# A change to a kernel

A Trainium2 kernel in raw Bass. Each change is traced through the code before it is run; then its result is given, and at the end why.

## The inputs

From the reference program:

~~~python
kernel_name = 'mk_early_fusion_embed_d1_tok_img768_r4_eb2b1b'
~~~

The reference program's inputs, by name, type and shape:

~~~text
x: float32 [16, 2, 128, 128]
x_txt: int32 [16, 128]
L0_tok_proj_w: float32 [192, 512]
L0_tok_proj_b: float32 [192]
L0_tok_pos_emb: float32 [1, 64, 192]
L0_txt_emb: float32 [50257, 192]
L0_attn_g1: float32 [192]
L0_attn_b1: float32 [192]
L0_attn_in_proj_w: float32 [768, 192]
L0_attn_conv_w: float32 [384, 4]
L0_attn_conv_b: float32 [384]
L0_attn_x_proj_w: float32 [44, 384]
L0_attn_dt_proj_w: float32 [384, 12]
L0_attn_dt_proj_b: float32 [384]
L0_attn_A_log: float32 [384, 16]
L0_attn_A_b_log: float32 [384, 16]
L0_attn_Dskip: float32 [384]
L0_attn_out_proj_w: float32 [192, 384]
L0_attn_g2: float32 [192]
L0_attn_b2: float32 [192]
L0_attn_fc1_w: float32 [384, 192]
L0_attn_fc1_b: float32 [384]
L0_attn_fc2_w: float32 [192, 384]
L0_attn_fc2_b: float32 [192]
L0_ffn_weights_in: float32 [21, 192]
L0_ffn_weights_out: float32 [21, 192]
~~~

## The kernel

This version passes the check below. Parts that the changes do not touch are left out, as marked.

~~~python
from contextlib import ExitStack
import concourse.bass as bass
from concourse import mybir
F32 = mybir.dt.float32
BF16 = mybir.dt.bfloat16
I32 = mybir.dt.int32
ALU = mybir.AluOpType
ACT = mybir.ActivationFunctionType
AX = mybir.AxisListType
NSEQ, LIMG, LTXT = 16, 64, 128
L = LIMG + LTXT
DIM, INNER, STATE, RANK = 192, 384, 16, 12
HALF = DIM // 2
CH = INNER // 128
XD = 2 * STATE + RANK
PER = 2
COLS = PER * L
BLOCKS = NSEQ // PER
TILES = 3
PATCH = 16
FEAT = 2 * PATCH * PATCH
FK = FEAT // 128
TAPS = 4
UNITS = CH * 2 * 16
QUADS = UNITS // 4
NODES = 21
EPS = 1e-5
RING_W, RING_H, RING_A = 3, 12, 4
PRE_USES, POST_USES = 26, 15
MOVES = 12 * 16
XH, CONV_F, GATE, CONV_B, XPROJ_F, XPROJ_B, DT_F, REP_F, REP_B, DT_B = 0, 3, 6, 9, 12, 13, 14, 17, 19, 21
OUTP, NORM_T, FC1, FC2, FFF_T, LOGITS, COEF_T, FFF_OUT = 0, 2, 4, 7, 9, 11, 12, 13
PRE_AT = [(0, 2), (3, 2), (6, 2),
          (9, 4), (14, 4), (19, 4),
          (24, 2), (27, 2), (30, 2),
          (34, 4), (39, 4), (44, 4),
          (49, 3), (54, 3),
          (58, 1), (60, 1), (62, 1),
          (65, 1), (67, 1), (69, 1), (71, 1),
          (74, 1), (76, 1), (78, 1)]
PRE_TAKEN = {at + n: u for u, (at, n) in enumerate(PRE_AT)}
PRE1_AT = (81, 84)
SILU_AT = {33: (0, True), 50: (1, False)}
SOFT_EXP, SOFT_LN = (64, 80), (66, 82)
SOFT_V = ((67, 69, 70, 71), (83, 85, 86, 87))
SPLIT_HI, SPLIT_REST = ((71, 72), (87, 88)), ((73, 74), (89, 90))
SPLIT_MID, SPLIT_LO = ((74, 75), (90, 91)), ((76, 77), (92, 93))
POST_AT = [(12, 2), (18, 1), (28, 1), (31, 1), (36, 2), (39, 2), (42, 2), (57, 2), (61, 1), (70, 1), (73, 1),
           (77, 1), (84, 1), (88, 1), (91, 1)]
POST_TAKEN = {14: 0, 20: 1, 30: 2, 32: 3, 38: 4, 41: 5, 44: 6, 60: 7, 63: 8, 72: 9, 75: 10, 78: 11, 86: 12, 89: 13, 92: 14}
GELU_AT, WALK_AT = 54, 80
NORM0_AT, NORM1_AT = (21, 25), (64, 67)
LN_AT = (16, 24, 38)
TAKE_AT = {5: 2, 37: 0, 69: 1}
def build(nc, A, out):
    ctx = ExitStack()
    with ctx:
        def sb(name, shape, dt=F32):
            return ctx.enter_context(nc.sbuf_tensor(name, shape, dt))
        def sem(name):
            return ctx.enter_context(nc.semaphore(name))
        ident = sb("ident", [128, 128])
        sel_spread = sb("sel_spread", [96, 4, 128], BF16)
        sel_sum = sb("sel_sum", [128, 4, 32])
        sel_rep = sb("sel_rep", [XD, 2, 128])
        w_in = sb("w_in", [HALF, 2, 2 * INNER])
        w_x = sb("w_x", [128, CH, XD])
        w_dt = sb("w_dt", [XD, INNER])
        w_out = sb("w_out", [128, CH, DIM])
        w_fc1 = sb("w_fc1", [HALF, 2, INNER])
        w_fc2 = sb("w_fc2", [128, CH, DIM])
        w_fin = sb("w_fin", [HALF, 2, NODES])
        w_fout = sb("w_fout", [NODES, DIM])
        taps = sb("taps", [128, CH, TAPS])
        diag_tap = sb("diag_tap", [128, CH, TAPS, 128])
        diag_skip = sb("diag_skip", [128, CH, 128])
        chan = sb("chan", [128, 4, CH])
        gains = sb("gains", [HALF, 4, 2])
        fc2_bias = sb("fc2_bias", [128, DIM])
        a_log = sb("a_log", [128, 2, 48])
        mhalf = sb("mhalf", [128, TILES])
        h0 = sb("h0", [128, BLOCKS * TILES * DIM])
        nrm = sb("nrm", [128, TILES, DIM])
        x1T = sb("x1T", [HALF, 2, COLS])
        xh = sb("xh", [128, CH, COLS])
        t_e = sb("t_e", [128, CH, COLS])
        t_u = sb("t_u", [128, CH, COLS])
        t_l = sb("t_l", [128, CH, COLS])
        xc = sb("xc", [128, 2, 2, CH, COLS])
        gate = sb("gate", [128, 2, CH, COLS])
        xdbl = sb("xdbl", [XD, 2, COLS])
        parts = sb("parts", [128, 2, 3, CH * COLS], BF16)
        spread = sb("spread", [128, 2, 2, CH, 4 * COLS], BF16)
        rep = sb("rep", [128, 2, 2, 2, COLS])
        decay = sb("decay", [128, RING_A, COLS + 1])
        hring = sb("hring", [128, RING_H, COLS])
        yz = sb("yz", [128, CH, COLS])
        hh = sb("hh", [128, TILES, DIM])
        h1 = sb("h1", [128, TILES, DIM])
        pnrm = sb("pnrm", [128, TILES, DIM])
        pT = sb("pT", [HALF, 2, COLS])
        gl = sb("gl", [128, CH, COLS])
        st = sb("st", [128, TILES, 6])
        mean0 = sb("mean0", [128, BLOCKS * TILES])
# ... lines 105 to 113 left out
        act_l = sb("act_l", [128, TILES, NODES])
        go_r = sb("go_r", [128, 2, TILES, NODES])
        go_l = sb("go_l", [128, 2, TILES, NODES])
        tree = sb("tree", [128, 2, TILES, NODES])
        tsum = sb("tsum", [128, 2, TILES])
        coefT = gl[0:NODES, 0, :]
        best = sb("best", [128, NSEQ])
        besti = sb("besti", [128, 2, NSEQ], I32)
        flag = sb("flag", [128, NSEQ])
        tok = sb("tok", [128, NSEQ], I32)
        boff = sb("boff", [128, NSEQ], I32)
        early = spread[:, :, :, :, :].rearrange("p a b c x -> p (a b c x)").bitcast(F32)
        shifted, plain, eq, run = (early[:, i * 2048:(i + 1) * 2048] for i in range(4))
        hflat = hring[:, :, :].rearrange("p a b -> p (a b)")
        patches = hflat[:, 0:FK * 1024].rearrange("p (k t) -> p k t", k=FK)
        pflat = parts[:, :, :, :].rearrange("p a b c -> p (a b c)").bitcast(F32)
        w_tok = pflat[:, 0:FK * DIM].rearrange("p (k d) -> p k d", k=FK)
        pos = pflat[:, 768:768 + DIM]
        tok_bias = pflat[:, 960:960 + DIM]
        jrow = pflat[:, 1152:1152 + LTXT]
        ps = ctx.enter_context(nc.psum_tensor("ps", [128, 8, 512], F32))
        DT = [ps[:, i, 0:COLS] for i in (0, 1)]
        BU = [ps[:, i, 0:COLS] for i in (2, 3, 4)]
        Y, PRE, POST = (ps[:, i, 0:COLS] for i in (5, 6, 7))
        S = {n: sem(n) for n in (
            "txt_loaded", "img_loaded", "w_loaded", "best_ready", "keyT_ready", "rosa_idx", "ids_lo",
            "ids_hi", "emb_lo", "emb_hi", "text_masked", "img_ready", "img_taken", "img_done", "consts_set",
            "key_ready", "exp_a", "a_ready", "diag_ready", "pro",
            "dt_filled", "bu_filled", "decay_ready", "bu_ready", "state_ready", "prod_ready", "reduced",
            "y_taken", "pre_full", "pre_free", "post_full", "post_free",
            "ln0_ve", "ln0_rs", "ln1_ve", "ln1_rs", "x1_ready", "pre_v",
            "soft_e", "soft_l", "dt_ready", "hi_ready", "rest_ready", "mid_ready", "lo_ready",
            "hh_ve", "hh_rs", "m_ready", "h1_ve", "h1_rs", "v_ready", "post_v", "act_ready", "coef_ready",
            "soft_v", "hh_u", "mean_kept", "hh_b", "h1_sum", "tree_v", "sent_f_dt", "sent_f_dtu", "sent_b_dt", "sent_b_dtu",
            "out_sent", "silu_done", "gelu_done")}
        SENT = (("sent_f_dt", "sent_f_dtu"), ("sent_b_dt", "sent_b_dtu"))
        def at_least(eng, name, k, per, more):
            if isinstance(k, int) and k * per + more <= 0:
                return
            eng.wait_ge(S[name], k * per + more)
        def tile(k, t):
            return h0[:, bass.ds((k * TILES + t) * DIM, DIM)]
        def cols_of(a, t):
            if t < PER:
                return a[:, t * L + LIMG:(t + 1) * L]
            return a.rearrange("p (b l) -> p b l", b=PER)[:, :, 0:LIMG]
        def unit(n):
            return n // 32, n // 16 % 2, n % 16 // 4, n % 4
        sel_raw = t_u[0:96, :, :].rearrange("p c x -> p (c x)")[:, 0:4 * 128]
        WLOADS = [(sel_raw, "c_spread"), (sel_sum[:, :, :], "c_sum"), (sel_rep[:, :, :], "c_rep"),
                  (w_in[:, :, :], "w_in"), (w_x[:, :, :], "w_x"), (w_dt[:, :], "w_dt"), (w_out[:, :, :], "w_out"),
                  (w_fc1[:, :, :], "w_fc1"), (w_fc2[:, :, :], "w_fc2"), (w_fin[:, :, :], "w_fin"),
                  (w_fout[:, :], "w_fout"), (taps[:, :, :], "taps"), (chan[:, :, :], "chan"),
                  (gains[:, :, :], "gains"), (fc2_bias[:, :], "fc2_bias"), (a_log[:, :, :], "a_log")]
        block = ctx.enter_context(nc.Block())
        @block.sync
        def _(sp):
            xpad = A["x_pad"]
            sp.dma_start(shifted.rearrange("p (b i) -> p b i", b=NSEQ).bitcast(I32),
                         bass.AP(xpad.tensor, 0, [[1, 128], [2 * LTXT, NSEQ], [1, LTXT]])).then_inc(S["txt_loaded"], 16)
            sp.dma_start(plain.rearrange("p (b i) -> p b i", b=NSEQ).bitcast(I32),
                         bass.AP(xpad.tensor, LTXT, [[0, 128], [2 * LTXT, NSEQ], [1, LTXT]])).then_inc(S["txt_loaded"], 16)
            sp.dma_start(jrow, A["c_jrow"]).then_inc(S["txt_loaded"], 16)
            sp.dma_start(ident[:, :], A["c_ident"]).then_inc(S["txt_loaded"], 16)
            sp.dma_start(boff[:, :], A["c_boff"]).then_inc(S["txt_loaded"], 16)
            sp.dma_start(w_tok, A["w_tok"]).then_inc(S["img_loaded"], 16)
            sp.dma_start(pos, A["pos"]).then_inc(S["img_loaded"], 16)
            sp.dma_start(tok_bias, A["tok_bias"]).then_inc(S["img_loaded"], 16)
            sp.dma_start(patches, A["patches"]).then_inc(S["img_loaded"], 16)
            for dst, name in WLOADS:
                sp.dma_start(dst, A[name]).then_inc(S["w_loaded"], 16)
            def send_parts(kk, dr, i):
                at_least(sp, "lo_ready", kk, 4, 2 * dr + i + 1)
                at_least(sp, "bu_filled", kk, UNITS, -16 * (1 - dr))
                v = parts[:, i, :, :].rearrange("p s (c x) -> p s c x", c=CH)
                for s in range(3):
                    for q in range(4):
                        sp.dma_start(spread[32 * s:32 * s + 32, i, dr, :, q * COLS:(q + 1) * COLS],
                                     v[32 * q:32 * q + 32, s, :, :]).then_inc(S[SENT[dr][i]], 16)
            def store(kk):
                at_least(sp, "post_free", kk, POST_USES, POST_USES)
                for b in range(PER):
                    sp.dma_start(out[bass.ds(kk * PER + b, 1), LIMG:L, :].rearrange("b l d -> (b l) d"),
                                 h1[:, b, :]).then_inc(S["out_sent"], 16)
                    sp.dma_start(out[bass.ds(kk * PER + b, 1), 0:LIMG, :].rearrange("b l d -> (b l) d"),
                                 h1[b * LIMG:(b + 1) * LIMG, 2, :]).then_inc(S["out_sent"], 16)
            for dr in range(2):
                for i in range(2):
                    send_parts(0, dr, i)
            def body(k, pre, post):
                if pre:
                    for dr in range(2):
                        for i in range(2):
                            send_parts(k + 1, dr, i)
                if post:
                    store(k - 1)
# ... lines 210 to 216 left out
            store(7)
            sp.wait_ge(S["out_sent"], BLOCKS * 64)
        @block.gpsimd
        def _(pool):
            g = nc.gpsimd
            g.memset(mhalf[:, :], -0.5).then_inc(S["consts_set"], 1)
            pool.wait_ge(S["rosa_idx"], 1)
            for b in range(NSEQ):
                g.indirect_dma_start(tok[:, b:b + 1], None, A["x_ids"],
                                     bass.IndirectOffsetOnAxis(besti[:, 1, b:b + 1], 0))\
                    .then_inc(S["ids_lo" if b < PER else "ids_hi"], 16)
            for b in range(NSEQ):
                if b == 0:
                    pool.wait_ge(S["ids_lo"], 16 * PER)
                if b == PER:
                    pool.wait_ge(S["ids_hi"], 16 * (NSEQ - PER))
                t = b // PER * TILES + b % PER
                g.indirect_dma_start(h0[:, t * DIM:(t + 1) * DIM], None, A["emb"],
                                     bass.IndirectOffsetOnAxis(tok[:, b:b + 1], 0))\
                    .then_inc(S["emb_lo" if b < PER else "emb_hi"], 16)
            def power(var, res, kk, ready, done, per=1):
                at_least(pool, ready, kk, 1, 1)
                g.tensor_tensor(res, var, mhalf[:, :], ALU.pow).then_inc(S[done], 1)
            def pre1(kk, step):
                if step == 0:
                    power(ve[:, :], rs0[:, bass.ds(kk * TILES, TILES)], kk, "ln0_ve", "ln0_rs")
                else:
                    power(ve[:, :], rs1[:, :], kk, "ln1_ve", "ln1_rs")
            def prod(k, par, n):
                c, dr, j, q = unit(n)
                at_least(pool, "state_ready", k, UNITS, n + 1)
                h = hring[:, n % RING_H, :]
                g.tensor_tensor(h, h, rep[:, par, dr, 1, :], ALU.mult).then_inc(S["prod_ready"], 1)
            def body(k, par, pre2, pre1_, post):
                for n in range(UNITS):
                    prod(k, par, n)
                    if pre1_ and n in LN_AT[:2]:
                        pre1(k + 2, LN_AT.index(n))
                    if post and n == NORM0_AT[0]:
                        power(pve[:, :], prs[:, :], k - 1, "hh_ve", "hh_rs")
                    if post and n == NORM1_AT[0]:
                        power(pve[:, :], prs[:, :], k - 1, "h1_ve", "h1_rs")
            pool.wait_ge(S["consts_set"], 1)
            pre1(0, 0)
            pre1(0, 1)
            pre1(1, 0)
            pre1(1, 1)
            body(0, 0, True, True, False)
            with pool.Fori(0, 2) as it:
                body(it * 2 + 1, 1, True, True, True)
                body(it * 2 + 2, 0, True, True, True)
            body(5, 1, True, True, True)
            body(6, 0, True, False, True)
            body(7, 1, False, False, True)
            power(pve[:, :], prs[:, :], 7, "hh_ve", "hh_rs")
            power(pve[:, :], prs[:, :], 7, "h1_ve", "h1_rs")
        @block.scalar
        def _(act):
            a = nc.scalar.activation
            act.wait_ge(S["exp_a"], 1)
            a(a_log[:, :, :], a_log[:, :, :], ACT.Exp).then_inc(S["a_ready"], 1)
            def full(name, kk, per, i):
                at_least(act, name, kk, per, i + 1)
            def pre1(kk, half):
                full("pre_full", kk, PRE_USES, half)
                a(x1T[:, half, :], PRE[0:HALF, :], ACT.Identity, scale=gains[:, 0, half:half + 1],
                  bias=gains[:, 1, half:half + 1]).then_inc(S["pre_free"], 1)
            def pre2(kk, par, u):
# ... lines 285 to 307 left out
                else:
                    dr, which = divmod(u - REP_F, 2)
                    if u == REP_F:
                        at_least(act, "prod_ready", kk, UNITS, -UNITS)
                    a(rep[:, par, dr, which, :], PRE, ACT.Identity).then_inc(S["pre_free"], 1)
            def silu(kk, par, dr, with_gate):
                at_least(act, "pre_free", kk, PRE_USES, 2 + (CONV_B if dr == 0 else XPROJ_F))
                if with_gate:
                    a(gate[:, par, :, :], gate[:, par, :, :], ACT.Silu)
                a(xc[:, par, dr, :, :], xc[:, par, dr, :, :], ACT.Silu).then_inc(S["silu_done"], 1)
            def soft_exp(kk, dr):
                at_least(act, "pre_free", kk, PRE_USES, 2 + CH + (DT_F, DT_B)[dr])
                a(t_e[:, :, :], t_e[:, :, :], ACT.Exp, scale=-1.0).then_inc(S["soft_e"], 1)
            def soft_ln(kk, dr):
                at_least(act, "soft_e", kk, 2, dr + 1)
                at_least(act, "lo_ready", kk, 4, 2 * dr)
                a(t_u[:, :, :], t_e[:, :, :], ACT.Identity, bias=1.0)
                a(t_l[:, :, :], t_e[:, :, :], ACT.Ln, bias=1.0).then_inc(S["soft_l"], 1)
            def split_hi(kk, dr, i):
                at_least(act, "dt_ready", kk, 4, 2 * dr + i + 1)
                at_least(act, SENT[1 - dr][i], kk, MOVES, (dr - 1) * MOVES + dr * MOVES)
                a(parts[:, i, 0, :], (xh, t_e)[i][:, :, :].rearrange("p c x -> p (c x)"), ACT.Identity)\
                    .then_inc(S["hi_ready"], 1)
            def split_mid(kk, dr, i):
                at_least(act, "rest_ready", kk, 4, 2 * dr + i + 1)
                a(parts[:, i, 1, :], (t_u, t_l)[i][:, :, :].rearrange("p c x -> p (c x)"), ACT.Identity)\
                    .then_inc(S["mid_ready"], 1)
            def gelu(kk):
                at_least(act, "post_free", kk, POST_USES, FC2)
                a(gl[:, :, :], gl[:, :, :], ACT.Gelu).then_inc(S["gelu_done"], 1)
            def post(kk, u):
                if u in (NORM_T, NORM_T + 1):
                    full("post_full", kk, POST_USES, u)
                    half = u - NORM_T
                    a(pT[:, half, :], POST[0:HALF, :], ACT.Identity, scale=gains[:, 2, half:half + 1],
                      bias=gains[:, 3, half:half + 1]).then_inc(S["post_free"], 1)
                elif FC1 <= u < FC2:
                    full("post_full", kk, POST_USES, u)
                    c = u - FC1
                    a(gl[:, c, :], POST, ACT.Identity, bias=chan[:, 3, c:c + 1]).then_inc(S["post_free"], 1)
                elif u in (FFF_T, FFF_T + 1):
                    full("post_full", kk, POST_USES, u)
                    a(pT[:, u - FFF_T, :], POST[0:HALF, :], ACT.Identity).then_inc(S["post_free"], 1)
                elif u == LOGITS:
                    full("post_full", kk, POST_USES, u)
                    a(act_l[:, :, :].rearrange("p t n -> p (t n)"), POST[:, 0:TILES * NODES], ACT.Gelu)\
                        .then_inc(S["act_ready"], 1)
                elif u == COEF_T:
                    full("post_full", kk, POST_USES, u)
                    a(coefT, POST[0:NODES, :], ACT.Identity).then_inc(S["post_free"], 1)
            def decay_of(k, n):
                c, dr, j, q = unit(n)
                at_least(act, "dt_filled", k, UNITS, n + 1)
                at_least(act, "state_ready", k, UNITS, n - RING_A + 1)
                g = c * 16 + q * 4 + j
                lo = 1 if dr == 0 else 0
                src = DT[n % 2].rearrange("p (b l) -> p b l", b=PER)[:, :, lo:lo + L - 1]
                dst = decay[:, n % RING_A, 1:COLS + 1].rearrange("p (b l) -> p b l", b=PER)[:, :, 0:L - 1]
                a(dst, src, ACT.Exp, scale=a_log[:, dr, g:g + 1]).then_inc(S["decay_ready"], 1)
            def body(k, par, pre, pre1_, post_):
                for n in range(UNITS):
                    decay_of(k, n)
                    if pre:
                        if n in PRE_TAKEN:
                            pre2(k + 1, 1 - par, PRE_TAKEN[n])
                        if n in SILU_AT:
                            silu(k + 1, 1 - par, *SILU_AT[n])
                        for dr in range(2):
                            if n == SOFT_EXP[dr]:
                                soft_exp(k + 1, dr)
                            if n == SOFT_LN[dr]:
                                soft_ln(k + 1, dr)
                            if n in SPLIT_HI[dr]:
                                split_hi(k + 1, dr, SPLIT_HI[dr].index(n))
                            if n in SPLIT_MID[dr]:
                                split_mid(k + 1, dr, SPLIT_MID[dr].index(n))
                    if pre1_ and n - 2 in PRE1_AT:
                        pre1(k + 2, PRE1_AT.index(n - 2))
                    if post_ and n in POST_TAKEN:
                        post(k - 1, POST_TAKEN[n])
                    if post_ and n == GELU_AT:
                        gelu(k - 1)
# ... lines 390 to 419 left out
        def _(pe):
            mm = nc.tensor.matmul
            def pre_bank(kk, i):
                at_least(pe, "pre_free", kk, PRE_USES, i)
            def post_bank(kk, i):
                at_least(pe, "post_free", kk, POST_USES, i)
            def turn(bank, src, half, full):
                for t in range(TILES):
                    i = nc.tensor.transpose(cols_of(bank[0:HALF, :], t), src[:, t, half * HALF:(half + 1) * HALF],
                                            ident[:, :])
                i.then_inc(S[full], 1)
            def pre1(kk, half):
                if half == 0:
                    at_least(pe, "x1_ready", kk, 1, 1)
                pre_bank(kk, half)
                turn(PRE, nrm, half, "pre_full")
            def conv(dr, c, s):
                o, i = (slice(s, L), slice(0, L - s)) if dr == 0 else (slice(0, L - s), slice(s, L))
                return mm(PRE.rearrange("p (b l) -> p b l", b=PER)[:, :, o], diag_tap[:, c, TAPS - 1 - s, :],
                          xh[:, c, :].rearrange("p (b l) -> p b l", b=PER)[:, :, i],
                          start=(s == 0), stop=(s == TAPS - 1))
            def pre2(kk, par, u, s):
# ... lines 442 to 444 left out
                if u < CONV_F or GATE <= u < CONV_B:
                    e = u if u < CONV_F else CH + u - GATE
                    last = mm(PRE, w_in[:, s, e * 128:(e + 1) * 128], x1T[:, s, :], start=(s == 0), stop=(s == 1))
                elif u < GATE:
                    last = conv(0, u - CONV_F, s)
                elif u < XPROJ_F:
                    last = conv(1, u - CONV_B, s)
                elif u < DT_F:
                    dr = u - XPROJ_F
                    if s == 0:
                        at_least(pe, "silu_done", kk, 2, dr + 1)
                    last = mm(PRE[0:XD, :], w_x[:, s, :], xc[:, par, dr, s, :], start=(s == 0), stop=(s == CH - 1))
                elif u < REP_F or u >= DT_B:
                    dr, c = (0, u - DT_F) if u < REP_F else (1, u - DT_B)
                    last = mm(PRE, w_dt[:, c * 128:(c + 1) * 128], xdbl[:, dr, :], start=True, stop=True)
                else:
                    dr, which = divmod(u - REP_F, 2)
                    last = mm(PRE, sel_rep[:, which, :], xdbl[:, dr, :], start=True, stop=True)
                if s == steps - 1:
                    last.then_inc(S["pre_full"], 1)
            def by_token(col, width, t, terms):
                for b in range(1 if t < PER else PER):
                    rows, at = (slice(0, 128), t * L + LIMG) if t < PER else (slice(b * LIMG, (b + 1) * LIMG), b * L)
                    for i, (x, w) in enumerate(terms):
                        last = mm(ps[rows, 7, col:col + width], x[:, at:at + rows.stop - rows.start], w,
                                  start=(i == 0), stop=(i == len(terms) - 1), tile_position=(0, rows.start))
                return last
            def tokens(src, w, s, t):
                return by_token(s * DIM, DIM, t, [(src[:, c, :], w[:, c, :]) for c in range(CH)])
            def post(kk, u, s):
                if u in (OUTP, OUTP + 1):
                    if s == 0:
                        at_least(pe, "y_taken", kk, CH, CH)
                        post_bank(kk, u)
                    last = tokens(yz, w_out, s, s if u == OUTP else 2)
                    if s == POST_AT[u][1] - 1:
                        last.then_inc(S["post_full"], 1)
                elif u in (NORM_T, NORM_T + 1):
                    at_least(pe, "m_ready", kk, 1, 1)
                    post_bank(kk, u)
                    turn(POST, pnrm, u - NORM_T, "post_full")
                elif FC1 <= u < FC2:
                    if s == 0:
                        post_bank(kk, u)
                    c = u - FC1
                    last = mm(POST, w_fc1[:, s, c * 128:(c + 1) * 128], pT[:, s, :], start=(s == 0), stop=(s == 1))
                    if s == 1:
                        last.then_inc(S["post_full"], 1)
                elif u in (FC2, FC2 + 1):
                    if s == 0:
                        at_least(pe, "gelu_done", kk, 1, 1)
                        post_bank(kk, u)
                    last = tokens(gl, w_fc2, s, s if u == FC2 else 2)
                    if s == POST_AT[u][1] - 1:
                        last.then_inc(S["post_full"], 1)
                elif u in (FFF_T, FFF_T + 1):
                    at_least(pe, "v_ready", kk, 1, 1)
                    post_bank(kk, u)
                    turn(POST, pnrm, u - FFF_T, "post_full")
                elif u == LOGITS:
                    post_bank(kk, u)
                    for t in range(TILES):
                        last = by_token(t * NODES, NODES, t, [(pT[:, i, :], w_fin[:, i, :]) for i in range(2)])
                    last.then_inc(S["post_full"], 1)
                elif u == COEF_T:
                    at_least(pe, "coef_ready", kk, 1, 1)
                    post_bank(kk, u)
                    for t in range(TILES):
                        last = nc.tensor.transpose(ps[0:NODES, 7, t * 128:(t + 1) * 128], tree[:, 1, t, :], ident[:, :])
                    last.then_inc(S["post_full"], 1)
                else:
                    post_bank(kk, u)
                    for o, t in enumerate((0, 1) if u == FFF_OUT else (2,)):
                        last = mm(ps[:, 7, o * DIM:(o + 1) * DIM], coefT[:, t * 128:(t + 1) * 128], w_fout[:, :],
                                  start=True, stop=True)
                    last.then_inc(S["post_full"], 1)
            def spread_of(k, n):
                c, dr, j, q = unit(n)
                if n in (0, 16):
                    for i in range(2):
                        at_least(pe, SENT[dr][i], k, MOVES, MOVES)
                at_least(pe, "decay_ready", k, UNITS, n - 1)
                mm(DT[n % 2], sel_spread[:, j, :], spread[0:96, 0, dr, c, q * COLS:(q + 1) * COLS],
                   start=True, stop=True).then_inc(S["dt_filled"], 1)
                at_least(pe, "bu_ready", k, UNITS, n - RING_W + 1)
                mm(BU[n % RING_W], sel_spread[:, j, :], spread[0:96, 1, dr, c, q * COLS:(q + 1) * COLS],
                   start=True, stop=True).then_inc(S["bu_filled"], 1)
            def reduce(k, par, quad):
                c, dr, j, _ = unit(4 * quad)
                if quad % 8 == 0:
                    at_least(pe, "y_taken", k, CH, c)
                    for d in range(2):
                        mm(Y, diag_skip[:, c, :], xc[:, par, d, c, :], start=(d == 0), stop=False)
                at_least(pe, "prod_ready", k, UNITS, 4 * quad + 4)
                for q in range(4):
                    last = mm(ps[32 * q:32 * q + 32, 5, 0:COLS], sel_sum[:, j, :], hring[:, (4 * quad + q) % RING_H, :],
                              start=False, stop=(quad % 8 == 7), tile_position=(0, 32 * q))
                last.then_inc(S["reduced"], 1)
            def body(k, par, pre, pre1_, post_):
                for n in range(UNITS):
                    spread_of(k, n)
                    if n % 4 == 1:
                        q = n // 4
                        if q >= 2:
                            reduce(k, par, q - 2)
                        elif not (isinstance(k, int) and k == 0):
                            reduce(k - 1, 1 - par, QUADS - 2 + q)
                    if pre:
                        for u, (at, steps) in enumerate(PRE_AT):
                            if at <= n < at + steps:
                                pre2(k + 1, 1 - par, u, n - at)
                    if pre1_ and n in PRE1_AT:
                        pre1(k + 2, PRE1_AT.index(n))
                    if post_:
                        for u, (at, steps) in enumerate(POST_AT):
                            if at <= n < at + steps:
                                post(k - 1, u, n - at)
            pe.wait_ge(S["txt_loaded"], 5 * 16)
            pe.wait_ge(S["key_ready"], 1)
            for b in range(NSEQ):
                last = nc.tensor.transpose(ps[:, b // 4, b % 4 * 128:(b % 4 + 1) * 128], run[:, b * 128:(b + 1) * 128],
                                           ident[:, :])
            last.then_inc(S["keyT_ready"], 1)
            pe.wait_ge(S["img_loaded"], 4 * 16)
            for k in range(BLOCKS):
                if k >= 2:
                    pe.wait_ge(S["img_taken"], k - 1)
                for f in range(FK):
                    last = mm(ps[:, 4 + k % 2, 0:DIM], patches[:, f, k * 128:(k + 1) * 128], w_tok[:, f, :],
                              start=(f == 0), stop=(f == FK - 1))
                last.then_inc(S["img_ready"], 1)
            pe.wait_ge(S["w_loaded"], 16 * len(WLOADS))
            pe.wait_ge(S["diag_ready"], 1)
            pre1(0, 0)
            pre1(0, 1)
            for u in range(24):
                for s in range(PRE_AT[u][1]):
                    pre2(0, 0, u, s)
            pre1(1, 0)
            pre1(1, 1)
            pe.wait_ge(S["img_taken"], BLOCKS)
            body(0, 0, True, True, False)
            with pe.Fori(0, 2) as it:
                body(it * 2 + 1, 1, True, True, True)
                body(it * 2 + 2, 0, True, True, True)
            body(5, 1, True, True, True)
            body(6, 0, True, False, True)
            body(7, 1, False, False, True)
            reduce(7, 1, QUADS - 2)
            reduce(7, 1, QUADS - 1)
            for u in range(POST_USES):
                for s in range(POST_AT[u][1]):
                    post(7, u, s)
        @block.vector
        def _(dve):
            v = nc.vector
            class Steps:
                def __init__(self, name, per):
                    self.name, self.per, self.n = name, per, 0
                def done(self, ins, kk):
                    self.n += 1
                    ins.then_inc(S[self.name], 1)
                    dve.wait_ge(S[self.name], kk * self.per + self.n)
# ... lines 608 to 619 left out
            v.tensor_scalar(a_log[:, :, :], a_log[:, :, :], 80.0, None, ALU.min).then_inc(S["exp_a"], 1)
            v.tensor_copy(sel_spread[:, :, :].rearrange("p j m -> p (j m)"), sel_raw)
            for c in range(CH):
                for k in range(TAPS):
# ... lines 624 to 626 left out
            v.tensor_scalar(a_log[:, :, :], a_log[:, :, :], -1.0, None, ALU.mult).then_inc(S["diag_ready"], 1)
            dve.wait_ge(S["keyT_ready"], 1)
            once.done(v.tensor_reduce(best[:, :], ps[:, 0:4, :].rearrange("p a (b j) -> p (a b) j", j=128), AX.X,
                                      ALU.max), 0)
            v.tensor_scalar(flag[:, :], best[:, :], 128.0, None, ALU.is_ge)
# ... lines 632 to 636 left out
            for k in range(BLOCKS):
                dve.wait_ge(S["img_ready"], k + 1)
                v.tensor_tensor(tile(k, 2), ps[:, 4 + k % 2, 0:DIM], pos, ALU.add).then_inc(S["img_taken"], 1)
            dve.wait_ge(S["img_taken"], BLOCKS)
            def mask_text(b0, b1):
                for b in range(b0, b1):
                    x = tile(b // PER, b % PER)
                    last = v.tensor_scalar(x, x, flag[:, b:b + 1], None, ALU.mult)
                last.then_inc(S["text_masked"], 1)
            PRE_V = 5
            def after(sem_name, value):
                dve.wait_ge(S[sem_name], value)
                v.memset(pad[:, :], 0.0)
            def pre1(kk, step):
                if step == 0:
                    for t in range(TILES):
                        last = v.bn_stats(st[:, t, :], tile(kk, t))
                    last.then_inc(S["pre_v"], 1)
                    after("pre_v", kk * PRE_V + 1)
                    for t in range(TILES):
                        last = v.bn_aggr(mv1[:, :, t], st[:, t, :])
                    last.then_inc(S["pre_v"], 1)
                    dve.wait_ge(S["pre_v"], kk * PRE_V + 2)
                    v.tensor_copy(mean0[:, bass.ds(kk * TILES, TILES)], mv1[:, 0, :]).then_inc(S["mean_kept"], 1)
                    v.tensor_scalar(ve[:, :], mv1[:, 1, :], EPS, None, ALU.add).then_inc(S["ln0_ve"], 1)
                elif step == 1:
                    at_least(dve, "ln0_rs", kk, 1, 1)
                    at_least(dve, "mean_kept", kk, 1, 1)
                    at_least(dve, "pre_full", kk, PRE_USES, -PRE_USES + 2)
                    for t in range(TILES):
                        last = v.tensor_scalar(nrm[:, t, :], tile(kk, t), mean0[:, bass.ds(kk * TILES + t, 1)],
                                               rs0[:, bass.ds(kk * TILES + t, 1)], ALU.subtract, ALU.mult)
                    last.then_inc(S["pre_v"], 1)
                    dve.wait_ge(S["pre_v"], kk * PRE_V + 3)
                    for t in range(TILES):
                        last = v.bn_stats(st[:, t, :], nrm[:, t, :])
                    last.then_inc(S["pre_v"], 1)
                    after("pre_v", kk * PRE_V + 4)
                    for t in range(TILES):
                        last = v.bn_aggr(mv1[:, :, t], st[:, t, :])
                    last.then_inc(S["pre_v"], 1)
                    dve.wait_ge(S["pre_v"], kk * PRE_V + 5)
                    v.tensor_scalar(ve[:, :], mv1[:, 1, :], EPS, None, ALU.add).then_inc(S["ln1_ve"], 1)
                else:
                    at_least(dve, "ln1_rs", kk, 1, 1)
                    for t in range(TILES):
                        last = v.tensor_scalar(nrm[:, t, :], nrm[:, t, :], mv1[:, 0, t:t + 1], rs1[:, t:t + 1],
                                               ALU.subtract, ALU.mult)
                    last.then_inc(S["x1_ready"], 1)
            def flat(x):
                return x[:, :, :].rearrange("p c x -> p (c x)")
            def soft(kk, par, dr, step):
# ... lines 689 to 693 left out
                elif step == 1:
                    dve.wait_ge(S["soft_v"], base + 1)
                    v.tensor_tensor(flat(t_l), flat(t_l), flat(t_u), ALU.subtract).then_inc(S["soft_v"], 1)
                elif step == 2:
                    dve.wait_ge(S["soft_v"], base + 2)
# ... lines 699 to 703 left out
            def rest(kk, dr, i):
                at_least(dve, "hi_ready", kk, 4, 2 * dr + i + 1)
                v.tensor_tensor(flat((t_u, t_l)[i]), flat((xh, t_e)[i]), parts[:, i, 0, :], ALU.subtract)\
                    .then_inc(S["rest_ready"], 1)
            def low(kk, dr, i):
                at_least(dve, "mid_ready", kk, 4, 2 * dr + i + 1)
                v.tensor_tensor(parts[:, i, 2, :], flat((t_u, t_l)[i]), parts[:, i, 1, :], ALU.subtract)\
                    .then_inc(S["lo_ready"], 1)
            def take_y(k, par, c):
                at_least(dve, "reduced", k, QUADS, 8 * c + 8)
                if c == 0:
                    at_least(dve, "post_full", k, POST_USES, OUTP + 2 - POST_USES)
                v.tensor_tensor(yz[:, c, :], Y, gate[:, par, c, :], ALU.mult).then_inc(S["y_taken"], 1)
            POST_V = 5
            def two(x, u, first):
                return x[:, 0:2, :] if u == first else x[:, 2:3, :]
            def bank(u, first):
                n = 2 if u == first else 1
                return ps[:, 7, 0:n * DIM].rearrange("p (t d) -> p t d", d=DIM)
            def post(kk, u):
                if u in (OUTP, OUTP + 1):
                    at_least(dve, "post_full", kk, POST_USES, u + 1)
                    tiles = (0, 1) if u == OUTP else (2,)
                    for t in tiles:
                        last = v.tensor_scalar(hh[:, t, :], tile(kk, t), mean0[:, bass.ds(kk * TILES + t, 1)],
                                               rs0[:, bass.ds(kk * TILES + t, 1)], ALU.subtract, ALU.mult)
                    last.then_inc(S["hh_u"], 1)
                    dve.wait_ge(S["hh_u"], kk * 2 + u + 1)
                    x = two(hh, u, OUTP)
                    v.tensor_tensor(x, bank(u, OUTP), x, ALU.add).then_inc(S["post_free"], 1)
                elif u in (FC2, FC2 + 1):
                    at_least(dve, "post_full", kk, POST_USES, u + 1)
                    at_least(dve, "out_sent", kk, 64, 0)
                    x = two(h1, u, FC2)
                    v.tensor_tensor(x, bank(u, FC2), two(hh, u, FC2), ALU.add).then_inc(S["post_free"], 1)
                    dve.wait_ge(S["post_free"], kk * POST_USES + u + 1)
                    n = 2 if u == FC2 else 1
                    t = 0 if u == FC2 else 2
                    v.tensor_tensor(x, x, h0[:, bass.ds((kk * TILES + t) * DIM, n * DIM)]
                                    .rearrange("p (t d) -> p t d", d=DIM), ALU.add).then_inc(S["h1_sum"], 1)
                elif u in (FFF_OUT, FFF_OUT + 1):
                    at_least(dve, "post_full", kk, POST_USES, u + 1)
                    x = two(h1, u, FFF_OUT)
                    v.tensor_tensor(x, bank(u, FFF_OUT), x, ALU.add).then_inc(S["post_free"], 1)
# ... lines 748 to 776 left out
            TREE_V = 11
# ... lines 778 to 789 left out
                def level(n0, n1):
                    m = tree[:, 0:1, :, n0:n1].broadcast_to([128, 2, TILES, n1 - n0])
                    for off, go in ((1, go_l), (2, go_r)):
                        last = v.tensor_tensor(tree[:, :, :, 2 * n0 + off:2 * n1 + off - 1:2], m, go[:, :, :, n0:n1],
                                               ALU.mult)
                    s.done(last, kk)
# ... lines 796 to 806 left out
            def times_b(k, par, n):
                c, dr, j, q = unit(n)
                at_least(dve, "bu_filled", k, UNITS, n + 1)
                if n in (0, 16):
                    at_least(dve, "pre_free", k, PRE_USES, 2 + REP_F + 2 * dr + 2)
                if n % 4 == 0:
                    at_least(dve, "reduced", k, QUADS, n // 4 - 2)
                v.tensor_tensor(hring[:, n % RING_H, :], BU[n % RING_W], rep[:, par, dr, 0, :], ALU.mult)\
                    .then_inc(S["bu_ready"], 1)
            def scan(k, n):
                c, dr, j, q = unit(n)
                at_least(dve, "decay_ready", k, UNITS, n + 1)
                at_least(dve, "bu_ready", k, UNITS, n + 1)
                way = slice(None, None, 1 if dr == 0 else -1)
                h = hring[:, n % RING_H, :][:, way]
                v.tensor_tensor_scan(h, decay[:, n % RING_A, dr:dr + COLS][:, way], h, 0.0, ALU.mult, ALU.add)\
                    .then_inc(S["state_ready"], 1)
            def body(k, par, pre, pre1_, post_):
                for n in range(UNITS):
                    times_b(k, par, n)
                    if n:
                        scan(k, n - 1)
                    elif not (isinstance(k, int) and k == 0):
                        scan(k - 1, UNITS - 1)
                    if n in TAKE_AT:
                        c = TAKE_AT[n]
                        if c < CH - 1:
                            take_y(k, par, c)
                        elif not (isinstance(k, int) and k == 0):
                            take_y(k - 1, 1 - par, c)
                    if pre:
                        for dr in range(2):
                            if n in SOFT_V[dr]:
                                soft(k + 1, 1 - par, dr, SOFT_V[dr].index(n))
                            if n in SPLIT_REST[dr]:
                                rest(k + 1, dr, SPLIT_REST[dr].index(n))
                            if n in SPLIT_LO[dr]:
                                low(k + 1, dr, SPLIT_LO[dr].index(n))
                    if pre1_ and n in LN_AT:
                        pre1(k + 2, LN_AT.index(n))
                    if post_:
                        if n in POST_TAKEN:
                            post(k - 1, POST_TAKEN[n])
                        for which, at in enumerate((NORM0_AT, NORM1_AT)):
                            if n in at:
                                post_norm(k - 1, which, at.index(n))
                        if n == WALK_AT:
                            walk(k - 1)
            dve.wait_ge(S["emb_lo"], 16 * PER)
            mask_text(0, PER)
            dve.wait_ge(S["text_masked"], 1)
            for step in range(3):
                pre1(0, step)
            dve.wait_ge(S["emb_hi"], 16 * (NSEQ - PER))
            mask_text(PER, NSEQ)
            dve.wait_ge(S["text_masked"], 2)
            for dr in range(2):
# ... lines 864 to 872 left out
            with dve.Fori(0, 2) as it:
                body(it * 2 + 1, 1, True, True, True)
                body(it * 2 + 2, 0, True, True, True)
            body(5, 1, True, True, True)
            body(6, 0, True, False, True)
            body(7, 1, False, False, True)
            scan(7, UNITS - 1)
            take_y(7, 1, CH - 1)
            post(7, OUTP)
            post(7, OUTP + 1)
            post_norm(7, 0, 0)
            post_norm(7, 0, 1)
            post(7, FC2)
            post(7, FC2 + 1)
            post_norm(7, 1, 0)
            post_norm(7, 1, 1)
            walk(7)
            post(7, FFF_OUT)
            post(7, FFF_OUT + 1)
def constants():
    import numpy as np
    spread = np.zeros((3, 32, 4, STATE, 8), np.float32)
    total = np.zeros((STATE, 8, 4, 32), np.float32)
    for j in range(4):
        for d in range(8):
            spread[:, 8 * j + d, j, :, d] = 1
            total[:, d, j, 8 * j + d] = 1
    rep = np.zeros((XD, 2, STATE, 8), np.float32)
    for n in range(STATE):
        rep[n, 0, n, :] = 1
        rep[STATE + n, 1, n, :] = 1
    pos = np.arange(LTXT)
    return {
        "c_spread": spread.reshape(96, 4 * 128), "c_sum": total.reshape(128, 4, 32),
        "c_rep": rep.reshape(XD, 2, 128), "c_ident": np.eye(128, dtype=np.float32),
        "c_jrow": (pos[:, None] + pos[None, :] - 128).astype(np.float32),
        "c_boff": np.tile(np.arange(NSEQ) * LTXT + 1, (128, 1)).astype(np.int32),
    }
def kernel(x, x_txt, L0_tok_proj_w, L0_tok_proj_b, L0_tok_pos_emb, L0_txt_emb, L0_attn_g1, L0_attn_b1,
           L0_attn_in_proj_w, L0_attn_conv_w, L0_attn_conv_b, L0_attn_x_proj_w, L0_attn_dt_proj_w, L0_attn_dt_proj_b,
           L0_attn_A_log, L0_attn_A_b_log, L0_attn_Dskip, L0_attn_out_proj_w, L0_attn_g2, L0_attn_b2, L0_attn_fc1_w,
           L0_attn_fc1_b, L0_attn_fc2_w, L0_attn_fc2_b, L0_ffn_weights_in, L0_ffn_weights_out):
    import concourse.bacc as bacc
    import numpy as np
    from concourse.bass_utils import run_bass_kernel_spmd
    def chunks(w, n):
        w = np.asarray(w)
        return w.reshape(n, w.shape[0] // n, *w.shape[1:]).swapaxes(0, 1)
    side = 128 // PATCH
    px = np.asarray(x).reshape(NSEQ, 2, side, PATCH, side, PATCH).transpose(0, 1, 2, 4, 3, 5)
    px = px.reshape(NSEQ * LIMG, FEAT).T
    ids = np.asarray(x_txt)
    xw = np.asarray(L0_attn_x_proj_w)
    xw = np.concatenate([xw[RANK:], xw[:RANK]])
    dtw = np.zeros((XD, INNER), np.float32)
    dtw[2 * STATE:] = np.asarray(L0_attn_dt_proj_w).T
    spread_a = lambda a: np.asarray(a).reshape(48, 8, STATE).transpose(2, 1, 0).reshape(128, 48)
    arrays = {
        "patches": chunks(px, FK), "w_tok": chunks(np.asarray(L0_tok_proj_w).T, FK),
        "pos": np.tile(np.asarray(L0_tok_pos_emb)[0], (PER, 1)),
        "tok_bias": np.tile(np.asarray(L0_tok_proj_b), (128, 1)),
        "x_pad": np.concatenate([np.full_like(ids, -1), ids], 1), "x_ids": ids.reshape(-1, 1),
        "emb": np.asarray(L0_txt_emb),
        "w_in": chunks(np.asarray(L0_attn_in_proj_w).T, 2), "w_x": chunks(xw.T, CH), "w_dt": dtw,
# ... lines 937 to 941 left out
        "fc2_bias": np.tile(np.asarray(L0_attn_fc2_b), (128, 1)),
# ... lines 943 to 947 left out
    for name, a in arrays.items():
        given[f"in_{name}"] = a = np.ascontiguousarray(a)
        aps[name] = nc.dram_tensor(f"in_{name}", a.shape, mybir.dt.from_np(a.dtype), kind="ExternalInput").ap()
    out = nc.dram_tensor("out_0", (NSEQ, L, DIM), F32, kind="ExternalOutput").ap()
# ... lines 952 to 955 left out
~~~

## The check

Each version is built for the chip and then run in the instruction-level simulator with its race detector on. The run must end, and the outputs must be finite and agree with the reference within bounds. A version can fail by a data race, a semaphore race, a deadlock, NaN or inf, wrong values, a read of memory that it has not written, or a refusal by the build. The simulator fills memory that was never written with NaN and refuses most reads of bytes that still belong to an earlier tile.

## Change 1, to the kernel above

~~~diff
--- before.py
+++ after.py
@@ -25,7 +25,7 @@
 QUADS = UNITS // 4
 NODES = 21
 EPS = 1e-5
-RING_W, RING_H, RING_A = 3, 12, 4
+RING_D, RING_W, RING_H, RING_A = 3, 2, 12, 4
 PRE_USES, POST_USES = 26, 15
 MOVES = 12 * 16
 XH, CONV_F, GATE, CONV_B, XPROJ_F, XPROJ_B, DT_F, REP_F, REP_B, DT_B = 0, 3, 6, 9, 12, 13, 14, 17, 19, 21
@@ -132,8 +132,8 @@
         tok_bias = pflat[:, 960:960 + DIM]
         jrow = pflat[:, 1152:1152 + LTXT]
         ps = ctx.enter_context(nc.psum_tensor("ps", [128, 8, 512], F32))
-        DT = [ps[:, i, 0:COLS] for i in (0, 1)]
-        BU = [ps[:, i, 0:COLS] for i in (2, 3, 4)]
+        DT = [ps[:, i, 0:COLS] for i in range(RING_D)]
+        BU = [ps[:, RING_D + i, 0:COLS] for i in range(RING_W)]
         Y, PRE, POST = (ps[:, i, 0:COLS] for i in (5, 6, 7))
         S = {n: sem(n) for n in (
             "txt_loaded", "img_loaded", "w_loaded", "best_ready", "keyT_ready", "rosa_idx", "ids_lo",
@@ -361,7 +361,7 @@
                 at_least(act, "state_ready", k, UNITS, n - RING_A + 1)
                 g = c * 16 + q * 4 + j
                 lo = 1 if dr == 0 else 0
-                src = DT[n % 2].rearrange("p (b l) -> p b l", b=PER)[:, :, lo:lo + L - 1]
+                src = DT[n % RING_D].rearrange("p (b l) -> p b l", b=PER)[:, :, lo:lo + L - 1]
                 dst = decay[:, n % RING_A, 1:COLS + 1].rearrange("p (b l) -> p b l", b=PER)[:, :, 0:L - 1]
                 a(dst, src, ACT.Exp, scale=a_log[:, dr, g:g + 1]).then_inc(S["decay_ready"], 1)
             def body(k, par, pre, pre1_, post_):
@@ -523,12 +523,12 @@
                 if n in (0, 16):
                     for i in range(2):
                         at_least(pe, SENT[dr][i], k, MOVES, MOVES)
-                at_least(pe, "decay_ready", k, UNITS, n - 1)
-                mm(DT[n % 2], sel_spread[:, j, :], spread[0:96, 0, dr, c, q * COLS:(q + 1) * COLS],
-                   start=True, stop=True).then_inc(S["dt_filled"], 1)
                 at_least(pe, "bu_ready", k, UNITS, n - RING_W + 1)
                 mm(BU[n % RING_W], sel_spread[:, j, :], spread[0:96, 1, dr, c, q * COLS:(q + 1) * COLS],
                    start=True, stop=True).then_inc(S["bu_filled"], 1)
+                at_least(pe, "decay_ready", k, UNITS, n - RING_D + 1)
+                mm(DT[n % RING_D], sel_spread[:, j, :], spread[0:96, 0, dr, c, q * COLS:(q + 1) * COLS],
+                   start=True, stop=True).then_inc(S["dt_filled"], 1)
             def reduce(k, par, quad):
                 c, dr, j, _ = unit(4 * quad)
                 if quad % 8 == 0:
~~~

### Trace

1. Hunks in order.
 - Constants: `RING_D` = 3 appears and `RING_W` falls from 3 to 2; `RING_H` 12 and `RING_A` 4 stay.
 - PSUM: `DT` becomes banks 0, 1, 2 and `BU` becomes banks 3, 4.
 - `decay_of`: the source is `DT[n % RING_D]`.
 - `spread_of`: the BU matmul with its `bu_ready` wait now precedes the DT matmul; the DT wait becomes `decay_ready` at `n - RING_D + 1`. Semaphores touched are `bu_ready`, `bu_filled`, `decay_ready` and `dt_filled`; the operands read are `spread[0:96, 1, ...]` and `spread[0:96, 0, ...]`.

2. Bank map: 3 DT banks plus 2 BU banks give 0 to 4, and `Y, PRE, POST` keep 5, 6, 7. A 384-column fp32 output takes 1536 bytes of a 2048-byte bank. Every `DT` use is indexed by `RING_D`, and every `BU` use, `times_b` included, by `RING_W`. UNITS = 3*2*16 = 96 divides by both 3 and 2, so slots line up across blocks.

3. DT reuse. In block 0, n=0, 1, 2 give values -2, -1, 0 and skip the wait. At n=3 the wait is 1, so decay 0 has read bank 0. At n=50 it is 48, so decay 47 has finished with slot 2. At n=95 it is 93, so decay 92 is done, also slot 2. For k=1, n=0 the wait is 94, covering unit 93 of the block before, slot 0. This ring is closed by `decay_ready`.

4. BU reuse. At n=2 the wait is 1, so times_b 0 has read bank 3. At n=50 it is 49, covering unit 48 in the same slot; at n=95 it is 94, covering unit 93. The prologue also uses banks 0 to 5, but `pe.wait_ge(S["img_taken"], BLOCKS)` stands before `body(0, ...)`, and the DVE makes those increments after its `keyT_ready` reduction, which `once.done` waits for.

5. Does the shorter BU ring deadlock? PE at n needs times_b(n-2), which the DVE reaches after scan(n-4). That scan needs decay n-4, hence DT n-4, already issued. times_b(4m) needs m-2 reductions, the last issued at PE iteration 4m-3. `take_y` at n=37 needs reduce 7, issued at PE iteration 37, whose BU wait is only times_b(35). At n=5 the carried-over reduction is at PE iteration 5, needing times_b(3). No cycle shows in the printed lines.

6. What did the old order in `spread_of` supply to others? The SP queue refills `spread` in `send_parts`, for both i=0 (read by DT) and i=1 (read by BU). Its guard on the readers is `at_least(sp, "bu_filled", kk, UNITS, -16 * (1 - dr))`; no `dt_filled` wait is there. Formerly BU n followed DT n on PE. The Trainium skill's TensorE page says matmuls start and complete in program order, so `bu_filled` then covered the DT read as well. Now BU n comes first.

7. Numbers for the first refill, `send_parts(1, 0, 0)`, during block 0. The guard values are `lo_ready` >= 5 and `bu_filled` >= 80. `lo_ready` 5 comes from `low(1, 0, 0)` at DVE n=76, so it can be met before unit 79. `bu_filled` reaches 80 when BU(79) completes. Unit 79 is c=2, dr=0, j=3, q=3; its DT matmul is issued after that and reads `spread[0:96, 0, 0, 2, 1152:1536]`. The DMAs write `spread[32*s:32*s+32, 0, 0, :, q*COLS:(q+1)*COLS]` for q=0 to 3, the q=3 one covering those bytes.

8. Does another line order them? DT(79) waits on `decay_ready` >= 77, which concerns PSUM. `lo_ready` depends on DVE iteration 76 or 77 work, which needs units up to about 77, never DT(79). SP itself waits on nothing further. So a DMA write and a PE read of the same SBUF bytes are unordered. The same occurs for dr=1: `bu_filled` >= 96 is met by BU(95), with `lo_ready` 7 from DVE n=90, while DT(95) reads `spread[0:96, 0, 1, 2, ...]`.

9. Remaining places. The `SENT` waits at n=0 and 16 still precede both matmuls, so the forward direction holds. The i=1 refill remains covered, since its reader is BU itself. `pre2` and `soft` are partly left out, and nothing here rests on them.

10. Weighing: the rings, banks and waits hold, but the swap takes the last DT read of each direction out from under `bu_filled`. The missing order exists in every block from the first refill, whatever the actual timing, so the race detector should report it before any wrong value is compared. Forecast: a data race on `spread`.

Verdict before the run: it fails with a data race (chance of passing: 4 in 100).

### Result

The version failed with a data race.

~~~text
RaceCondition: Single-core race (core 0)
WRITE(spread) without proper synchronization with prior op READ(spread) which is PE instruction #402, but this WRITE is only synchronized with PE instructions through #401. The current op is SDMA packets on HWDGE queue of SP (qSPDynamicHW) engines 0,1,2,3,4,5,6,7,8,9,10,11,12,13,14,15 (#76 on engine 0).
Prior Instruction I-5980 :  PE Matmult wait:S[decay_ready]>=77 out=[dt.float32@ps_set+512:[[4096, 128], [1, 384]]] in=[dt.bfloat16@spread_set+4224:[[18432, 96], [1, 384]], dt.bfloat16@sel_spread_set+384:[[512, 96], [1, 128]]] start_tensor_calc=True stop_tensor_calc=True tile_size=(128, 128) tile_position=(0, 0)  update:S[dt_filled]++1
Current Instruction I-134 :  SP DMACopy out=[dt.bfloat16@spread_set+1152:[[18432, 32], [1536, 3], [1, 384]]] in=[dt.bfloat16@parts_set+663552:[[6912, 32], [384, 3], [1, 384]]] queue=qSPDynamicHW mode=Copy oob_is_err=True cce_op=AluOpType.bypass single_packet=False ant_dge_precooked=False  update:S[sent_f_dt]+=16
~~~

## Trying a fix

Steps 6 to 8 found this. PE #402 is DT(79): `decay_ready` 77, bank offset 512, `spread` offset 4224. The SP copy at 1152 is q=3, s=0 of `send_parts(1, 0, 0)`. `bu_filled` covers only BU(79), #401; the guard needs the later `dt_filled`.

~~~diff
--- before.py
+++ after.py
@@ -185,5 +185,5 @@
             def send_parts(kk, dr, i):
                 at_least(sp, "lo_ready", kk, 4, 2 * dr + i + 1)
-                at_least(sp, "bu_filled", kk, UNITS, -16 * (1 - dr))
+                at_least(sp, "dt_filled", kk, UNITS, -16 * (1 - dr))
                 v = parts[:, i, :, :].rearrange("p s (c x) -> p s c x", c=CH)
                 for s in range(3):
~~~

DT(n) is now the last reader in `spread_of`, so `dt_filled` at 80 or 96 covers both matmuls for both values of `i` and `dr`. Both counters gain 96 per block, so the thresholds stand. DT(79) needs only decay 76, and DT(95) only decay 92; neither needs the refill it releases, so no cycle appears. The residual risk is a hazard of the two-bank BU ring that this race hid. Chance of passing: 93 in 100.

The patched version passed the check.

The pass confirms the cure: the `dt_filled` wait puts the refills behind both reads, with the rings and the swap kept. The i=1 refills wait for a DT matmul that does not read the bytes they write, but SP has already met that threshold for i=0. The forecast's "needs only decay 76" is false: BU(79) stands ahead and waits for `bu_ready` 78, as BU(95) does for 94. The patched version was not run on a chip.

## Why change 1 failed

A refill's guard must cover the last read of the bytes it overwrites. Which read is the last comes from `send_parts` and the order in `spread_of`: with DT first, program order on PE, stated in the Trainium skill's TensorE page, let the BU increment vouch for both.

A chip is exposed too: the Trainium skill's page "Trainium Architecture — The Big Picture" says engines synchronize only through semaphores, and none that SP waited on covered the last DT read. Whether it strikes was not run.

The trace in hindsight. The forecast was right. Step 7 decided it, with its threshold and last DT read, and step 8 carried it to the unordered pair.

Step 8 is false in "`lo_ready` 7 from DVE n=90": `SPLIT_LO[1]` is (92, 93), so `low(1, 1, 0)` runs at n=92. The `bu_filled` >= 96 argument for dr=1 survives that.

Step 10 is false in "every block from the first refill": the DVE's `body(7, 1, False, False, True)` makes no new parts for SP to send, so it is blocks 0 to 6.

The patched version keeps the ring sizes, the banks and the swapped order, so its pass bears out steps 2 to 5 in the simulator: no bank race and no deadlock. The dr=1 race was not reported separately; the patched guard serves both directions.

To carry over. When two matmuls that read one buffer swap places, check which of them increments the semaphore that the buffer's refilling DMA waits on: that increment covers only the matmuls issued up to it.
